# Retiming the W1 preparation and early loads, and moving the first chunk's split remainders into a PSUM bank

A Trainium2 kernel in raw Bass, reviewed for correctness before it was run.

## The reference

~~~python
import numpy as np
import jax
import jax.numpy as jnp
def _softmax(x, axis=-1):
    return jax.nn.softmax(x, axis=axis)
def _gelu(x):
    return jax.nn.gelu(x, approximate=True)
def _silu(x):
    return jax.nn.silu(x)
def _sigmoid(x):
    return jax.nn.sigmoid(x)
def _layernorm(x, axis=-1, eps=1e-05):
    m = jnp.mean(x, axis=axis, keepdims=True)
    v = jnp.var(x, axis=axis, keepdims=True)
    return (x - m) / jnp.sqrt(v + eps)
def _scatter_add(tgt, idx, src, axis=0):
    return tgt.at[idx].add(src)
def _segment_sum(src, seg, n):
    return jax.ops.segment_sum(src, seg, n)
kernel_name = 'mk_cond_seq_d2_seqx_r4_0ed798'
def setup_inputs(seed: int=0):
    np.random.seed(seed)
    _w = jnp.asarray
    def _rec_inputs():
        import jax
        import jax.numpy as jnp
        _rk = jax.random.key(seed)
        x = -0.000125 + 0.9999 * jax.random.normal(jax.random.fold_in(_rk, 1), (8, 512, 256), jnp.float32)
        _lenS = 512 - jax.random.randint(jax.random.fold_in(_rk, 7), (8,), 0, max(1, 512 // 4) + 1, jnp.int32)
        _lenS2 = 512 - jax.random.randint(jax.random.fold_in(_rk, 8), (8,), 0, max(1, 512 // 4) + 1, jnp.int32)
        itok_B_0_15 = jax.random.randint(jax.random.fold_in(_rk, 11), (8,), 0, 16, jnp.int32)
        itok_B_34_63 = jax.random.randint(jax.random.fold_in(_rk, 13), (8,), 34, 64, jnp.int32)
        fside_Bx16xSxS_0 = -1.47943e-05 + 1.00017 * jax.random.normal(jax.random.fold_in(_rk, 14), (8, 16, 512, 512), jnp.float32)
        _validS = jnp.arange(512)[None, :] < _lenS[:, None]
        _validS2 = jnp.arange(512)[None, :] < _lenS2[:, None]
        _causal = jnp.tril(jnp.ones((512, 512), dtype=bool))
        mask_Bx1xSxS_bk0 = jnp.logical_not(jnp.broadcast_to(_validS[:, None, None, :], (8, 1, 512, 512)))
        return (x, itok_B_0_15, itok_B_34_63, fside_Bx16xSxS_0, mask_Bx1xSxS_bk0)
    x, itok_B_0_15, itok_B_34_63, fside_Bx16xSxS_0, mask_Bx1xSxS_bk0 = _rec_inputs()
    def _L0_cond_setup():
        import jax, jax.numpy as jnp
        import numpy as np
        B, S, D = (32, 256, 256)
        A = 64
        E = 16
        LN_EPS = 1e-05
        key = jax.random.key(seed)
        ks = jax.random.split(key, 10)
        s = lambda fan_in: 1.0 / np.sqrt(fan_in)
        return {'hidden_states': jax.random.normal(ks[0], (B, S, D), dtype=jnp.float32), 'domain_id': jax.random.randint(ks[1], (B,), 0, E, dtype=jnp.int64), 'down_W': jax.random.uniform(ks[2], (A, D), jnp.float32, -s(D), s(D)), 'down_b': jax.random.uniform(ks[3], (A,), jnp.float32, -s(D), s(D)), 'up_W': jax.random.uniform(ks[4], (D, A), jnp.float32, -s(A), s(A)), 'up_b': jax.random.uniform(ks[5], (D,), jnp.float32, -s(A), s(A)), 'expert_W': jax.random.uniform(ks[6], (E, A, A), jnp.float32, -s(A), s(A)), 'expert_b': jax.random.uniform(ks[7], (E, A), jnp.float32, -s(A), s(A)), 'domain_emb': jax.random.normal(ks[8], (E, A), dtype=jnp.float32), 'ln_gamma': jnp.ones((D,), jnp.float32), 'ln_beta': jnp.zeros((D,), jnp.float32)}
    _L0_cond_all = _L0_cond_setup()
    _L0_cond_in = {k: v for k, v in _L0_cond_all.items() if k in ('down_W', 'down_b', 'up_W', 'up_b', 'expert_W', 'expert_b', 'domain_emb', 'ln_gamma', 'ln_beta')}
    del _L0_cond_all
    def _L1_cond_setup():
        import jax, jax.numpy as jnp
        import numpy as np
        import math
        D_MODEL = 256
        N_HEAD = 16
        HEAD_DIM = D_MODEL // N_HEAD
        D_FF = 1024
        NUM_STEPS = 100.0
        RESCALE = 4000.0
        EPS = 1e-05
        def _sin_emb(t):
            half = D_MODEL // 2
            x = t.astype(jnp.float32) / NUM_STEPS * RESCALE
            freqs = jnp.exp(jnp.arange(half, dtype=jnp.float32) * (-math.log(10000.0) / (half - 1)))
            e = x[:, None] * freqs[None, :]
            return jnp.concatenate([jnp.sin(e), jnp.cos(e)], axis=-1)
        def _ln(x):
            m = jnp.mean(x, axis=-1, keepdims=True)
            v = jnp.var(x, axis=-1, keepdims=True)
            return (x - m) / jnp.sqrt(v + EPS)
        def _gelu2(x):
            return x * jax.nn.sigmoid(1.702 * x)
        key = jax.random.key(seed)
        ks = jax.random.split(key, 24)
        B, S, D, F = (4, 128, D_MODEL, D_FF)
        std = 0.02
        inp = {'src': jax.random.normal(ks[0], (B, S, D), dtype=jnp.float32), 'src_mask': jax.random.randint(ks[1], (B, 1, S, S), 0, 2).astype(bool), 'timestep': jax.random.randint(ks[2], (B,), 0, 100, dtype=jnp.int32), 'attention_bias': jax.random.normal(ks[3], (B, N_HEAD, S, S), dtype=jnp.float32), 'W_ada': jax.random.normal(ks[4], (D, 2 * D), dtype=jnp.float32) * std, 'b_ada': jnp.zeros((2 * D,), dtype=jnp.float32), 'Wq': jax.random.normal(ks[5], (D, D), dtype=jnp.float32) * std, 'bq': jnp.zeros((D,), dtype=jnp.float32), 'Wk': jax.random.normal(ks[6], (D, D), dtype=jnp.float32) * std, 'bk': jnp.zeros((D,), dtype=jnp.float32), 'Wv': jax.random.normal(ks[7], (D, D), dtype=jnp.float32) * std, 'bv': jnp.zeros((D,), dtype=jnp.float32), 'Wo': jax.random.normal(ks[8], (D, D), dtype=jnp.float32) * std, 'bo': jnp.zeros((D,), dtype=jnp.float32), 'W1': jax.random.normal(ks[9], (D, F), dtype=jnp.float32) * std, 'b1': jnp.zeros((F,), dtype=jnp.float32), 'W2': jax.random.normal(ks[10], (F, D), dtype=jnp.float32) * std, 'b2': jnp.zeros((D,), dtype=jnp.float32), 'g2': jnp.ones((D,), dtype=jnp.float32), 'beta2': jnp.zeros((D,), dtype=jnp.float32)}
        return inp
    _L1_cond_all = _L1_cond_setup()
    _L1_cond_in = {k: v for k, v in _L1_cond_all.items() if k in ('W_ada', 'b_ada', 'Wq', 'bq', 'Wk', 'bk', 'Wv', 'bv', 'Wo', 'bo', 'W1', 'b1', 'W2', 'b2', 'g2', 'beta2')}
    del _L1_cond_all
    return {'x': x, 'itok_B_0_15': itok_B_0_15, 'itok_B_34_63': itok_B_34_63, 'fside_Bx16xSxS_0': fside_Bx16xSxS_0, 'mask_Bx1xSxS_bk0': mask_Bx1xSxS_bk0, 'L0_cond_down_W': _L0_cond_in['down_W'], 'L0_cond_down_b': _L0_cond_in['down_b'], 'L0_cond_up_W': _L0_cond_in['up_W'], 'L0_cond_up_b': _L0_cond_in['up_b'], 'L0_cond_expert_W': _L0_cond_in['expert_W'], 'L0_cond_expert_b': _L0_cond_in['expert_b'], 'L0_cond_domain_emb': _L0_cond_in['domain_emb'], 'L0_cond_ln_gamma': _L0_cond_in['ln_gamma'], 'L0_cond_ln_beta': _L0_cond_in['ln_beta'], 'L1_cond_W_ada': _L1_cond_in['W_ada'], 'L1_cond_b_ada': _L1_cond_in['b_ada'], 'L1_cond_Wq': _L1_cond_in['Wq'], 'L1_cond_bq': _L1_cond_in['bq'], 'L1_cond_Wk': _L1_cond_in['Wk'], 'L1_cond_bk': _L1_cond_in['bk'], 'L1_cond_Wv': _L1_cond_in['Wv'], 'L1_cond_bv': _L1_cond_in['bv'], 'L1_cond_Wo': _L1_cond_in['Wo'], 'L1_cond_bo': _L1_cond_in['bo'], 'L1_cond_W1': _L1_cond_in['W1'], 'L1_cond_b1': _L1_cond_in['b1'], 'L1_cond_W2': _L1_cond_in['W2'], 'L1_cond_b2': _L1_cond_in['b2'], 'L1_cond_g2': _L1_cond_in['g2'], 'L1_cond_beta2': _L1_cond_in['beta2']}
def reference(x, itok_B_0_15, itok_B_34_63, fside_Bx16xSxS_0, mask_Bx1xSxS_bk0, L0_cond_down_W, L0_cond_down_b, L0_cond_up_W, L0_cond_up_b, L0_cond_expert_W, L0_cond_expert_b, L0_cond_domain_emb, L0_cond_ln_gamma, L0_cond_ln_beta, L1_cond_W_ada, L1_cond_b_ada, L1_cond_Wq, L1_cond_bq, L1_cond_Wk, L1_cond_bk, L1_cond_Wv, L1_cond_bv, L1_cond_Wo, L1_cond_bo, L1_cond_W1, L1_cond_b1, L1_cond_W2, L1_cond_b2, L1_cond_g2, L1_cond_beta2):
    import jax
    import jax.numpy as jnp
    def _L0_cond_ref(hidden_states, domain_id, down_W, down_b, up_W, up_b, expert_W, expert_b, domain_emb, ln_gamma, ln_beta):
        import jax, jax.numpy as jnp
        import numpy as np
        B, S, D = (32, 256, 256)
        A = 64
        E = 16
        LN_EPS = 1e-05
        residual = hidden_states
        hidden = jnp.einsum('bsd,ad->bsa', hidden_states, down_W) + down_b
        hidden = jax.nn.gelu(hidden, approximate=False)
        valid = (domain_id >= 0) & (domain_id < E)
        idx = jnp.clip(domain_id, 0, E - 1)
        Wsel = expert_W[idx]
        bsel = expert_b[idx]
        expert_out = jnp.einsum('bsa,boa->bso', hidden, Wsel) + bsel[:, None, :]
        domain_output = jnp.where(valid[:, None, None], expert_out, hidden)
        hidden = domain_output + domain_emb[idx][:, None, :]
        hidden = jnp.einsum('bsa,da->bsd', hidden, up_W) + up_b
        x = hidden + residual
        mu = jnp.mean(x, axis=-1, keepdims=True)
        var = jnp.mean(jnp.square(x - mu), axis=-1, keepdims=True)
        return (x - mu) * jax.lax.rsqrt(var + LN_EPS) * ln_gamma + ln_beta
    def _L1_cond_ref(src, src_mask, timestep, attention_bias, W_ada, b_ada, Wq, bq, Wk, bk, Wv, bv, Wo, bo, W1, b1, W2, b2, g2, beta2):
        import jax, jax.numpy as jnp
        import numpy as np
        import math
        D_MODEL = 256
        N_HEAD = 16
        HEAD_DIM = D_MODEL // N_HEAD
        D_FF = 1024
        NUM_STEPS = 100.0
        RESCALE = 4000.0
        EPS = 1e-05
        def _sin_emb(t):
            half = D_MODEL // 2
            x = t.astype(jnp.float32) / NUM_STEPS * RESCALE
            freqs = jnp.exp(jnp.arange(half, dtype=jnp.float32) * (-math.log(10000.0) / (half - 1)))
            e = x[:, None] * freqs[None, :]
            return jnp.concatenate([jnp.sin(e), jnp.cos(e)], axis=-1)
        def _ln(x):
            m = jnp.mean(x, axis=-1, keepdims=True)
            v = jnp.var(x, axis=-1, keepdims=True)
            return (x - m) / jnp.sqrt(v + EPS)
        def _gelu2(x):
            return x * jax.nn.sigmoid(1.702 * x)
        B, S, D = src.shape
        emb = jax.nn.silu(_sin_emb(timestep)) @ W_ada + b_ada
        scale, shift = jnp.split(emb[:, None, :], 2, axis=-1)
        x = _ln(src) * (1.0 + scale) + shift
        q = (x @ Wq + bq).reshape(B, S, N_HEAD, HEAD_DIM).transpose(0, 2, 1, 3)
        k = (x @ Wk + bk).reshape(B, S, N_HEAD, HEAD_DIM).transpose(0, 2, 1, 3)
        v = (x @ Wv + bv).reshape(B, S, N_HEAD, HEAD_DIM).transpose(0, 2, 1, 3)
        scores = jnp.einsum('bhqd,bhkd->bhqk', q / math.sqrt(HEAD_DIM), k)
        scores = scores + attention_bias
        scores = jnp.where(src_mask, -jnp.inf, scores.astype(jnp.float32))
        probs = jax.nn.softmax(scores, axis=-1).astype(v.dtype)
        ctx = jnp.einsum('bhqk,bhkd->bhqd', probs, v)
        ctx = ctx.transpose(0, 2, 1, 3).reshape(B, S, D)
        x = x + (ctx @ Wo + bo)
        h = _ln(x) * g2 + beta2
        ff = _gelu2(h @ W1 + b1) @ W2 + b2
        return x + ff
    x = _L0_cond_ref(x, itok_B_0_15, L0_cond_down_W, L0_cond_down_b, L0_cond_up_W, L0_cond_up_b, L0_cond_expert_W, L0_cond_expert_b, L0_cond_domain_emb, L0_cond_ln_gamma, L0_cond_ln_beta)
    x = _L1_cond_ref(x, mask_Bx1xSxS_bk0, itok_B_34_63, fside_Bx16xSxS_0, L1_cond_W_ada, L1_cond_b_ada, L1_cond_Wq, L1_cond_bq, L1_cond_Wk, L1_cond_bk, L1_cond_Wv, L1_cond_bv, L1_cond_Wo, L1_cond_bo, L1_cond_W1, L1_cond_b1, L1_cond_W2, L1_cond_b2, L1_cond_g2, L1_cond_beta2)
    return x
_drawn_inputs = setup_inputs
def setup_inputs(seed=0):
    import zlib
    import numpy as np
    out = dict(_drawn_inputs(seed))
    spreads = {'L0_cond_ln_gamma': (1.0, 0.2),
     'L0_cond_ln_beta': (0.0, 0.1),
     'L1_cond_b_ada': (0.0, 0.1),
     'L1_cond_bq': (0.0, 0.8),
     'L1_cond_bk': (0.0, 0.8),
     'L1_cond_bv': (0.0, 0.268),
     'L1_cond_bo': (0.0, 0.1),
     'L1_cond_b1': (0.0, 0.1),
     'L1_cond_b2': (0.0, 0.1),
     'L1_cond_g2': (1.0, 0.6),
     'L1_cond_beta2': (0.0, 0.684)}
    factors = {'fside_Bx16xSxS_0': 8.0, 'L0_cond_down_b': 8.0, 'L1_cond_Wq': 8.0, 'L1_cond_Wk': 8.0}
    for name, (base, spread) in spreads.items():
        noise = np.random.default_rng([zlib.crc32(name.encode()), seed]).standard_normal(out[name].shape)
        drawn = base * np.exp(spread * noise) if base else spread * noise
        out[name] = jnp.asarray(drawn.astype(out[name].dtype))
    for name, factor in factors.items():
        out[name] = (out[name] * factor).astype(out[name].dtype)
    return out
~~~

## The kernel before

This version passed the check below.

Parts that the change does not touch are left out, as marked.

~~~python
from contextlib import ExitStack
import numpy as np
import concourse.bass as bass
from concourse import mybir
F32 = mybir.dt.float32
BF16 = mybir.dt.bfloat16
I32 = mybir.dt.int32
U8 = mybir.dt.uint8
ALU = mybir.AluOpType
ACT = mybir.ActivationFunctionType
P = 128
B, S, D = 8, 512, 256
H, HD = 16, 16
A, E = 64, 16
F = 1024
EPS = 1e-5
CH = 256
NCH = B * S // CH
CT = D // P
FT = F // P
GH = 4
NG = H // GH
TI = 2 * H
TG = 2 * GH
KT = S // P
LAG = 3
PARTS = dict(q=(0, 1, 2, 0, 1, 2, 0, 1), k=(1, 2, 0, 2, 0, 1, 0, 1))
NB = 8
XR = 4
MASKED = 1e30
BIG = 3.0e38
K_SLOTS = 5
DVE_MOVES = (9, 11, 12, 14, 16, 18, 21, 24, 25, 26, 28)
LAST_DVE_MOVES = DVE_MOVES + (30,)
RUNS = [(0, 3, 1), (48, 3, 2), (96, 2, 0)]
PE_AT = dict(up=0.3, v=(1.0, 2.0), q=(8.6, 10.0), xt1=13.0, k=(15.6, 16.3), down=21.6,
             pv=(13.6, 21.6, 29.6, 5.6), spread=(22.3, 6.3))
ACT_AT = dict(q=(11.0, 12.3), widen=(18.3, 2.3), spread=(23.6, 7.0), k=(17.0, 18.0), xT1=14.0, gelu=26.6)
DVE_AT = dict(x1=1.6, st0=2.3, mv0=2.6, v=3.0, n1=4.0, n2=6.3, st1=7.0, mv1=7.6, m1=8.3, m2=10.6, q=(11.6, 13.0),
              k=(17.6, 18.6), recip=(17.6, 1.6), ctx=(24.6, 8.6))
SP_AT = dict(tail=1.0, x=3.0, q=13.6, stack=(17.0, 19.0, 26.0), mask=12.0, mod=12.3, xt=27.0, k=19.6,
             keys=(20.3, 22.0, 27.0))
POOL_AT = dict(rs0=6, rs1=8, xs=10, mask=16, rs2=16)
MID = dict(wo=(21.0, 21.6), x2=22.6, st2=23.6, mv2=24.3, copy=25.0, hn=27.0, ht=28.6)
FIRST_AT = dict(k_hi=3.6, rest=(1.3, 5.0), mid=(2.3, 6.6), low=(3.3, 7.6))
EXPERTS_AT = dict(turn=9.6, spread=11.6, fold=(15.0, 20.0, 25.0), copy=(17.0, 22.3, 27.3))
DVE_FIRST = dict(x1=4.6, st0=5.0, mv0=5.3, n1=6.6, n2=8.0, st1=8.6, mv1=9.0, m1=9.6, m2=10.6)
FFN = dict(hT=30.0, w1=(3.0, 4.0, 8.0, 9.0, 13.0, 13.6, 17.6, 18.3), tanh=(5.0, 9.6, 14.3, 19.0),
           gate=(6.0, 10.3, 15.3, 19.6), w2=(19.0, 20.0, 23.6, 24.6, 25.6, 26.0, 27.0, 28.0), out=29.6, store=31.0)
W1_AT = dict(sums=(8.0, 9.0, 10.0, 15.0, 15.6, 16.6), scale=(18.6, 20.3), lift=(21.0, 22.0))
GATE = 1.702 / 2
LAST = NCH
VEC = {"bq": 0, "bk": 2, "g2": 4, "beta2": 6, "b1": 8, "down_b": 16, "freq": 17}
TWO_PI = 2 * np.pi
C1 = 6.28125
C2 = float(np.round((TWO_PI - C1) * 2**21) / 2**21)
C3 = float(TWO_PI - C1 - C2)
MAGIC = 1.5 * 2.0**23
PI_IN = 3.1415925
def stages(i):
    return dict(attn=0 <= i < NCH, prev=1 <= i <= NCH, nxt=0 <= i + 1 < NCH, pre=0 <= i + 2 < NCH,
                qv=0 <= i + 1 < NCH, down=i % 2 == 1 and 0 <= i + 3 < NCH)
def mid_at(m):
    at = MID
    if m == NCH - 2:
        at = dict(wo=(10.0, 10.3), x2=11.6, st2=12.3, mv2=13.3, copy=14.0, hn=16.0, ht=17.3)
    if m == NCH - 1:
        at = dict(wo=(9.6, 10.0), x2=10.3, st2=10.6, mv2=11.0, copy=11.3, hn=12.0, ht=12.3)
    return absolute(at, m + 1)
def ffn_at(f):
    at, i = dict(FFN, hT=FFN["hT"] - TI), f + 2
    if f == NCH - 3:
        at = dict(at, w1=(0.3, 1.0, 2.0, 3.0, 5.0, 5.3, 10.6, 11.0), tanh=(2.3, 4.3, 7.0, 12.3),
# ... lines 74 to 109 left out
def build(nc, x, x_t, t_tok, e_tok, bias, mask, downT, upT, up_b, experts, gamma, beta,
# ... lines 111 to 116 left out
    def dram(name, shape, dt):
        return nc.dram_tensor(name, shape, dt, kind="Internal").ap()
# ... lines 119 to 123 left out
    with ExitStack() as ctx:
        def sb(name, shape, dt=F32):
            return ctx.enter_context(nc.sbuf_tensor(name, shape, dt))
        def ps(name):
            return ctx.enter_context(nc.psum_tensor(name, [P, 512], F32))
        def sem(name):
            return ctx.enter_context(nc.semaphore(name))
# ... lines 131 to 210 left out
        tp = [ps("tp0"), ps("tp1")]
        pv = ps("pv")
        la, lb, lc = ps("la"), ps("lb"), ps("lc")
        def norm_bank(a):
            return sc[0] if a == 1 else la
        def q_bank(c):
            return tp[0] if c == 0 else lb
        def v_bank(c):
            return lc if c == 0 else lb
        def k_bank(c):
            return sc[1] if c == 1 else lb
        def early_bank(what, m):
            return {("k0", 0): tp[0], ("k1", 0): pv, ("q0", 0): tp[1],
                    ("k0", 1): la, ("k1", 1): pv, ("q0", 1): tp[0]}[what, m]
        k_first = ctxn[:, :, :].rearrange("p c t -> p (c t)")
        q_first = rin
        q_picked = pt1[:, 0:GH * CH].rearrange("p (h t) -> p h t", h=GH)
        k_rest = hT
        def rows_out(a):
            return {0: outb[:, :].rearrange("p (j n) -> p j n", j=2), 1: hn}.get(a, xm)
        def w1_bank(f, p):
            banks = {NCH - 1: (lc, sc[0], sc[1], tp[0]), NCH - 2: (lc, lb, lc, lb), NCH - 3: (lc, lb, lc, lc)}
            return banks.get(f, (lc, lc, lc, lc))[p]
        def w2_rows(f, j):
            return pv[:, 0:D] if f == NCH - 1 and j == 1 else la[:, j * D:(j + 1) * D]
        def w1_fix_bank(half):
            return (lc, la)[half]
        def inverse_bank(ri):
            return sc[0] if ri == 2 * NCH - 1 else pv
        def tanh_of(f, p):
            return mask_f[:, p % 2, :] if f == NCH - 1 else th[:, :]
        names = """
            vec_in down_in ada_in up_in norm_in k_w_in q_w_in v_w_in b2_in wo_in w1_in w2_in expert0_in experts_in
            idx_ready setup_act setup_chain eff0 eff emb_sum emb_ready emb_out turned0 turned spread0
            spread fold_sum folded scaled w1_parts p_w1_sums a_w1_scaled d_w1 mask_in mask_ready masked
            sc_ready smax probs pt_ready copied_v copied_a pv_done x_in x1_in xt_in p_down
            a_gelu p_up d_x1 d_mv0 g_rs0 mod_in d_mv1 g_rs1 d_xm p_xt1 a_xt1 p_q p_k a_q0 a_q1 a_k0 a_k1
            d_qr d_kr d_q d_k p_v d_v g_xs q_out pre_chain mid_chain pool_chain
            d_recip a_wide p_rin a_rin d_ctx p_wo d_x2 a_x2 d_mv2 g_rs2 d_hn p_ht a_hT g_x2 p_w1 a_th d_act
            p_w2 d_out p_w2_half d_out_half out_half_out out_out eff_parts mod0_in zeros gated fold1_sum folded1 xt_second_in v_zero modt_sum modt_ready half_p half_hi half_rest half_mid half_lo k0_first k1_first q0_first q0_picked of_head""".split()
# ... lines 251 to 258 left out
        def _(sp):
# ... lines 260 to 275 left out
            def store_keys(c):
                sp.wait_ge(s["d_k"], c + 1)
                for m in range(2):
                    cols = slice(m * CH, (m + 1) * CH)
# ... lines 280 to 283 left out
            def store_early_keys(c, m):
                if m == 0:
                    sp.wait_ge(s["half_lo"], 2)
                else:
                    sp.wait_ge(s["d_k"], c + 1)
                cols = slice(m * CH, (m + 1) * CH)
                sp.dma_start(k_d[c, m, 0:3].rearrange("n p t -> p n t"), kb[c][:, :, cols]).then_inc(k_out[c % 2][m], 16)
                sp.dma_start(k_d[c, m, 3:5].rearrange("n p t -> p n t"), kb[c][:, 0:2, cols]).then_inc(k_out[c % 2][m], 16)
            def load_queries(i, g):
                wait(sp, s["sc_ready"], TI * (i - 1) + TG * (g + 1))
# ... lines 294 to 354 left out
            for n in (slice(0, 2), slice(2, 3)):
                sp.dma_start(q_d[0, 1, n].rearrange("n p t -> p n t"), qb[:, n, CH:2 * CH]).then_inc(s["q_out"], 16)
            load_mod(1)
            store_early_keys(1, 1)
# ... lines 359 to 364 left out
            load("b2_in", [(b2_r[:, :], b2.to_broadcast([P, D]))])
            sp.wait_ge(s["half_lo"], 1)
            sp.dma_start(q_d[0, 0].rearrange("n p t -> p n t"), qb[:, :, 0:CH]).then_inc(q0_out, 16)
            store_early_keys(0, 0)
            store_early_keys(1, 0)
            load_queries(0, 2)
            load_keys(0, 2)
            load_bias(NB + 2)
            def body(i, attn, prev, nxt, pre, qv, down):
                a, c = i + 2, i + 1
                AT = SP_AT
                def steps(t, at):
                    n = H * i + int(t) // 2 + 5
                    if t % 2 == 0 and NB + 3 <= n < NCH * H:
                        load_bias(n)
                    if i == 0 and t == 14.0:
                        load("w1_in", [(w1_s[:, :, :], w1.rearrange("(c p) n -> p c n", p=P))])
                    if i == 1 and t == 4.0:
                        load("w2_in", [(w2_s[:, :, :], w2.rearrange("(c p) n -> p c n", p=P))])
                    if i == 0 and t == 19.6:
                        load_keys(0, 0)
                    if attn and t == (13.0 if i == 0 else AT["tail"]):
                        load_queries(i, NG - 1)
                        if i % 2 == 0:
                            load_keys(i // 2, NG - 1)
                    if pre and a + 1 < NCH and t == AT["x"]:
                        load_x(a + 1)
                    if qv and t == AT["q"]:
                        store_queries(c)
                    if nxt and t in AT["stack"]:
                        load_queries(i + 1, AT["stack"].index(t))
                    if nxt and t == AT["mask"]:
                        load_mask(i + 1)
# ... lines 398 to 403 left out
                    if nxt and i % 2 == 1 and t in AT["keys"]:
                        load_keys((i + 1) // 2, AT["keys"].index(t))
                    for f in range(max(0, i - 2), min(i, NCH)):
                        when = ffn_at(f)
# ... lines 408 to 425 left out
        def _(pool):
            count = [0]
            def link(ins):
                count[0] += 1
                ins.then_inc(s["pool_chain"], 1)
                pool.wait_ge(s["pool_chain"], count[0])
            link(pool.memset(down_w[:, :, A:P], 0.0))
# ... lines 433 to 437 left out
            def mask_head(i, hh):
# ... lines 439 to 441 left out
                tile = bias_s[:, n % NB, :, :]
                pool.tensor_tensor(tile, mask_f[:, :, :], tile, ALU.subtract).then_inc(s["masked"], 1)
            def mask_half(hh, j):
                pool.wait_ge(bias_in[hh], 16)
                pool.wait_ge(s["mask_ready"], 1)
                tile = bias_s[:, hh, j, :]
                pool.tensor_tensor(tile, mask_f[:, j, :], tile, ALU.subtract).then_inc(s["masked"], 1)
            def convert_mask(i):
                pool.wait_ge(s["mask_in"], 16 * (i + 1))
# ... lines 451 to 482 left out
            ok, bad = sm[:, 2, 0:B], sm[:, 3, 0:B]
            def effective(b0, b1, part):
                n = b1 - b0
                okb = ok[0:A, b0:b1].unsqueeze(2).to_broadcast([A, n, A + 1])
# ... lines 487 to 518 left out
            def body(i, attn, prev, nxt, pre, qv, down):
                a, m = i + 2, i - 1
                AT = POOL_AT
# ... lines 522 to 545 left out
        def _(pe):
# ... lines 547 to 648 left out
            def fold_expert(b, bank, j):
                return pe.matmul(bank[0:A + 1, j * D:(j + 1) * D], ew_t0[:, b, :] if b < 2 else ew_t[:, b - 2, :], up_w, start=True, stop=True)
            def keep_busy(times):
                for n in range(times):
                    pe.matmul(lb[:, 0:2 * P], th[:, 0:P], th[:, 2 * P:4 * P], start=True, stop=True)
            pe.wait_ge(s["zeros"], 1)
            keep_busy(9)
            pe.wait_ge(s["vec_in"], 64)
            pe.wait_ge(s["down_in"], 32)
            adapter_down(0, 0)
            adapter_down(0, 1)
            put_rows(0)
            keep_busy(3)
            pe.wait_ge(s["eff0"], 1)
            turn_experts(0, 2, pv, "turned0")
            pe.wait_ge(s["up_in"], 32)
            pe.wait_ge(s["spread0"], 1)
            fold_expert(0, tp[1], 0).then_inc(s["fold_sum"], 1)
            pe.wait_ge(s["folded"], 1)
            adapter_up(0)
            fold_expert(1, sc[1], 0).then_inc(s["fold1_sum"], 1)
            put_rows(1)
            adapter_up(1)
            embedding()
            adapter_down(1, 0)
            adapter_down(1, 1)
            keep_busy(7)
            turn_modulation()
            turn_rows(0)
            turn_rows(1)
            early_parts(0)
            early_parts(1)
            def body(i, attn, prev, nxt, pre, qv, down):
                a, c = i + 2, i + 1
                AT = PE_AT
                def norm_steps(t):
                    if pre and t == AT["up"]:
                        wait(pe, s["a_xt1"], a)
                        wait(pe, s["d_out"], i - 2)
                        if i == 0:
                            pe.wait_ge(s["d_k"], 1)
                        if i == 2:
                            pe.wait_ge(s["d_w1"], 2)
                        adapter_up(a)
                    if qv and t in AT["q"]:
                        if t == AT["q"][0]:
                            pe.wait_ge(s["d_v"], 1 if i == 0 else c + 1)
                        queries(c, AT["q"].index(t))
                    if i == 0 and t == EXPERTS_AT["turn"]:
                        pe.wait_ge(s["eff"], 2)
                        pe.wait_ge(s["d_v"], 2)
                        turn_experts(2, B, lc, "turned")
                    if i == 0 and t in EXPERTS_AT["fold"]:
                        fold_late(EXPERTS_AT["fold"].index(t))
                    if i == 0 and t == 3.0:
                        pe.wait_ge(s["d_q"], 1)
                    if i == 0 and t in (4.0, 5.0):
                        if t == 4.0:
                            pe.wait_ge(s["v_w_in"], 48)
                            pe.wait_ge(s["d_k"], 2)
                        values(1, int(t) - 4)
                    if i == 0 and t in (6.0, 6.6):
                        values(0, (6.0, 6.6).index(t))
                    if qv and i > 0 and t in AT["v"]:
                        if t == AT["v"][0]:
                            pe.wait_ge(s["a_xt1"], c + 1)
                            pe.wait_ge(s["d_k"], c + 1)
                            pe.wait_ge(s["d_v"], c)
                            wait(pe, s["a_hT"], i - 1)
                        values(c, AT["v"].index(t))
                    if pre and t in AT["k"]:
                        if t == AT["k"][0]:
                            pe.wait_ge(s["a_xt1"], a + 1)
                            pe.wait_ge(s["d_q"], c + 1)
                        keys(a, AT["k"].index(t))
                    if pre and t == AT["xt1"]:
                        turn_rows(a)
                def shift_sums(half, piece):
                    cols = slice(half * 512, (half + 1) * 512)
                    if piece > 0:
                        last = pe.matmul(w1_fix_bank(half)[:, :], shift_w[:, piece - 1, :], w1_s[:, piece - 1, cols],
                                         start=False, stop=(piece == CT))
                        if piece == CT:
                            last.then_inc(s["p_w1_sums"], 1)
                        return
                    if half == 0:
# ... lines 735 to 742 left out
                def ffn_steps(f, at):
                    when = ffn_at(f)
                    if at in when["w1"]:
# ... lines 746 to 752 left out
                        if ft % 2 == 0 and w1_bank(f, p) is lb:
                            pe.wait_ge(s["d_q"], NCH)
                            pe.wait_ge(s["d_k"], NCH)
                            pe.wait_ge(s["d_act"], 4 * f + p - 1)
                        h = w1_bank(f, p)[:, (ft % 2) * CH:(ft % 2 + 1) * CH]
# ... lines 758 to 779 left out
                def mid_steps(m, at):
                    when = mid_at(m)
                    if at in when["wo"]:
                        j = when["wo"].index(at)
                        if j == 0:
                            pe.wait_ge(s["d_ctx"], 2 * m + 2)
                            pe.wait_ge(s["d_k"], min(a + 1, NCH))
                            pe.wait_ge(s["d_q"], min(c + 1, NCH))
                            wait(pe, s["a_hT"], m)
# ... lines 789 to 876 left out
        def _(act):
# ... lines 878 to 885 left out
            def copy_rows(a):
# ... lines 887 to 897 left out
                act.copy(xT1[a % 2][:, :, :].rearrange("p c n -> p (c n)"), norm_bank(a)[:, :]
                         ).then_inc(s["a_xt1"], 1)
            def queries(c, part):
                if part == 0:
                    act.wait_ge(s["p_q"], c + 1)
# ... lines 903 to 909 left out
                else:
                    act.wait_ge(s["d_qr"], c + 1)
                    act.copy(qb[:, 1, :], q_bank(c)[:, :]).then_inc(s["a_q1"], 1)
            def keys(c, part):
                if part == 0:
                    act.wait_ge(s["p_k"], c + 1)
# ... lines 916 to 922 left out
                else:
                    act.wait_ge(s["d_kr"], c + 1)
                    act.copy(kb[c % 2][:, 1, :], k_bank(c)[:, :]).then_inc(s["a_k1"], 1)
            def early_part(what, part):
                bank = early_bank(what, 1)[:, 0:CH]
                dst = (qb if what == "q0" else kb[int(what[1])])[:, part, CH:2 * CH]
                u = ("k0", "k1").index(what) + 1 if what != "q0" else 1
                if part == 0 and what == "q0":
                    act.wait_ge(s["p_q"], 1)
                    act.activation(dst, bank, ACT.Identity, bias=nbq[:, 1:2]).then_inc(s["a_q0"], 1)
                elif part == 0:
                    act.wait_ge(s["p_k"], u)
                    act.activation(dst, bank, ACT.Identity, bias=vec[:, VEC["bk"] + 1:VEC["bk"] + 2]
                                   ).then_inc(s["a_k0"], 1)
                elif what == "q0":
                    act.wait_ge(s["d_qr"], 1)
                    act.copy(dst, bank).then_inc(s["a_q1"], 1)
                else:
                    act.wait_ge(s["d_kr"], u)
                    act.copy(dst, bank).then_inc(s["a_k1"], 1)
            def first_part(u, part):
                if part == 0 and u == 2:
                    act.wait_ge(s["k1_first"], 1)
                if part == 1:
                    act.wait_ge(s["half_rest"], u)
                if u == 1:
                    ins = act.copy(qb[:, part, 0:CH], q_first[:, :])
                else:
                    src = k_rest if part else k_first.rearrange("p (c t) -> p c t", c=2)
                    for c in range(2):
                        ins = act.copy(kb[c][:, part, 0:CH], src[:, c, :])
                ins.then_inc(s["half_mid" if part else "half_hi"], 1)
            def load(sem_name, pairs):
                for dst, src in pairs:
                    act.dma_start(dst, src).then_inc(s[sem_name], 16)
            act.wait_ge(s["pool_chain"], 1)
            for b in range(2):
                act.copy(v_all[b][:, :, :], down_w[:, 0, A:A + 1].unsqueeze(2).to_broadcast(
                    [P, KT, HD + 2 * HD * H])).then_inc(s["v_zero"], 1)
            act.wait_ge(s["vec_in"], 64)
            load("norm_in", [(gamma_r[:, :], gamma.to_broadcast([P, D])), (beta_r[:, :], beta.to_broadcast([P, D]))])
            rows = ident[:, :].rearrange("p (d e) -> p e d", e=8)
            for h in range(GH):
                ins = act.activation(rwide[:, 0, HD * h:HD * h + HD], rows[:, h, :], ACT.Identity,
                                     accum_out=of_head[:, h:h + 1])
            ins.then_inc(s["of_head"], 1)
            load("k_w_in", [(wk_s[:, :, :], wk.rearrange("(c p) n -> p c n", p=P))])
            load("q_w_in", [(wq_s[:, :, :], wq.rearrange("(c p) n -> p c n", p=P))])
# ... lines 971 to 973 left out
            act.wait_ge(s["setup_act"], 1)
            act.activation(sm[:, 13, :], sm[:, 12, :], ACT.Exp, scale=-1.0).then_inc(s["setup_act"], 1)
            load("v_w_in", [(wv_s[:, :, :], wv.rearrange("(c p) n -> p c n", p=P)),
                            (bo_r[:, :], bo.to_broadcast([P, D])), (bv_r[:, :], bv.to_broadcast([P, D]))])
# ... lines 978 to 980 left out
            for ft in range(FT):
                ins = act.activation(b1_diag[:, ft, :], ident[:, :], ACT.Identity,
                                     scale=vec[:, VEC["b1"] + ft:VEC["b1"] + ft + 1])
            ins.then_inc(s["w1_parts"], 1)
            act.wait_ge(s["fold1_sum"], 1)
            act.copy(fold[:, 1, :], sc[1][0:A + 1, 0:D]).then_inc(s["folded1"], 1)
            adapter_gelu(1)
            act.wait_ge(s["q_w_in"], 16)
            wqf = wq_s[:, :, :].rearrange("p c n -> p (c n)")
            act.activation(wqf, wqf, ACT.Identity, scale=-0.25).then_inc(s["scaled"], 1)
            act.activation(sm[:, 13, :], sm[:, 12, :], ACT.Exp, scale=-1.0)
            act.wait_ge(s["modt_sum"], 1)
            act.copy(mod_t, lb[:, 0:4 * B]).then_inc(s["modt_ready"], 1)
            copy_rows(0)
            copy_rows(1)
# ... lines 996 to 1009 left out
            def body(i, attn, prev, nxt, pre, qv, down):
                a, c = i + 2, i + 1
                AT = ACT_AT
# ... lines 1013 to 1021 left out
                def ffn_steps(f, at):
# ... lines 1023 to 1028 left out
                    if at in when["tanh"]:
                        p = when["tanh"].index(at)
                        act.wait_ge(s["p_w1"], 4 * f + p + 1)
                        wait(act, s["d_act"], 4 * f + p - (1 if f == NCH - 1 else 0))
                        act.activation(tanh_of(f, p), w1_bank(f, p)[:, :], ACT.Tanh, scale=GATE
                                       ).then_inc(s["a_th"], 1)
                def mid_steps(m, at):
                    if at == mid_at(m)["copy"]:
                        act.wait_ge(s["d_mv2"], m + 1)
                        wait(act, s["d_out"], m - 1)
                        act.copy(x2s[m % 2][:, :], lb[:, :]).then_inc(s["a_x2"], 1)
                def steps(t, at):
                    norm_steps(t)
                    if i == 0 and t == EXPERTS_AT["spread"]:
                        act.wait_ge(s["turned"], 1)
                        act.copy(ew_t[0:A, :, 0:A], lc[0:A, 2 * A:B * A].rearrange("p (b o) -> p b o", o=A)
                                 ).then_inc(s["spread"], 1)
                    if i == 0 and t in FIRST_AT["mid"]:
                        first_part(FIRST_AT["mid"].index(t) + 1, 1)
                    if i == 0 and t == FIRST_AT["k_hi"]:
                        first_part(2, 0)
                    if i == 1 and t in W1_AT["scale"]:
                        ct = W1_AT["scale"].index(t)
                        act.wait_ge(s["p_w1_sums"], 2)
                        act.activation(w1_s[:, ct, :], w1_s[:, ct, :], ACT.Identity,
                                       scale=vec[:, VEC["g2"] + ct:VEC["g2"] + ct + 1]).then_inc(s["a_w1_scaled"], 1)
                    for f in range(max(0, i - 2), min(i, NCH)):
                        ffn_steps(f, at)
                    if i > 0:
                        mid_steps(i - 1, at)
                    for r in range(2):
                        if (prev if r else attn) and t == AT["widen"][r]:
                            ri = 2 * (i - r) + r
                            act.wait_ge(s["d_recip"], ri + 1)
                            wait(act, s["p_rin"], ri)
                            act.copy(rwide[:, :, :].rearrange("p j (h d) -> p j h d", d=HD),
                                     rinv[:, :, :].unsqueeze(3).to_broadcast([P, 2, 8, HD])).then_inc(s["a_wide"], 1)
                        if (prev if r else attn) and t == (4.3 if i == NCH else AT["spread"][r]):
                            ri = 2 * (i - r) + r
                            act.wait_ge(s["p_rin"], ri + 1)
                            wait(act, s["d_ctx"], ri)
                            act.copy(rin[:, :], inverse_bank(ri)[:, CH:2 * CH]).then_inc(s["a_rin"], 1)
                def soften(t):
                    hh, j = t // 2, t % 2
# ... lines 1073 to 1075 left out
                    tile = bias_s[:, (H * i + hh) % NB, j, :]
                    act.activation(tile, tile, ACT.Exp, bias=mx[:, t:t + 1], scale=-1.0,
                                   accum_out=sums[:, j, head_of(hh):head_of(hh) + 1]).then_inc(s["probs"], 1)
                def move(n):
                    act.wait_ge(s["pt_ready"], n + 1)
# ... lines 1081 to 1089 left out
        def _(dve):
            counts = dict(setup_chain=0, pre_chain=0, mid_chain=0)
            def step(chain, ins):
                counts[chain] += 1
                ins.then_inc(s[chain], 1)
            def after(chain):
                wait(dve, s[chain], counts[chain])
            def su(ins):
                step("setup_chain", ins)
                after("setup_chain")
# ... lines 1100 to 1214 left out
            def normalize_again(a):
# ... lines 1216 to 1221 left out
                last.then_inc(s["d_xm"], 1)
            def query_parts(c, part):
                bank = q_bank(c)
                if part == 0:
# ... lines 1226 to 1231 left out
                else:
                    dve.wait_ge(s["a_q1"], c + 1)
                    dve.tensor_tensor(qb[:, 2, :], bank[:, :], qb[:, 1, :], ALU.subtract).then_inc(s["d_q"], 1)
            def key_parts(c, part):
                bank, b = k_bank(c), kb[c % 2]
                if part == 0:
# ... lines 1238 to 1244 left out
                else:
                    dve.wait_ge(s["a_k1"], c + 1)
                    dve.tensor_tensor(b[:, 2, :], bank[:, :], b[:, 1, :], ALU.subtract).then_inc(s["d_k"], 1)
            def early_rest(what):
                bank, u = early_bank(what, 1)[:, 0:CH], 2 if what == "k1" else 1
                hi = (qb if what == "q0" else kb[int(what[1])])[:, 0, CH:2 * CH]
                bias = nbq[:, 1:2] if what == "q0" else vec[:, VEC["bk"] + 1:VEC["bk"] + 2]
                dve.wait_ge(s["a_q0" if what == "q0" else "a_k0"], u)
                dve.scalar_tensor_tensor(out=bank, in0=bank, scalar=bias, in1=hi, op0=ALU.add, op1=ALU.subtract
                                         ).then_inc(s["d_qr" if what == "q0" else "d_kr"], 1)
            def early_low(what):
                bank, u = early_bank(what, 1)[:, 0:CH], 2 if what == "k1" else 1
                b = qb if what == "q0" else kb[int(what[1])]
                dve.wait_ge(s["a_q1" if what == "q0" else "a_k1"], u)
                dve.tensor_tensor(b[:, 2, CH:2 * CH], bank, b[:, 1, CH:2 * CH], ALU.subtract
                                  ).then_inc(s["d_q" if what == "q0" else "d_k"], 1)
            def pick_head(h):
                dve.tensor_scalar(q_picked[:, h, :], early_bank("q0", 0)[:, 0:CH], nbq[:, 0:1], of_head[:, h:h + 1],
                                  ALU.add, ALU.mult).then_inc(s["q0_picked"], 1)
            def first_rest(u):
                dve.wait_ge(s["half_hi"], u)
                if u == 1:
                    ins = dve.tensor_tensor(q_first[:, :], q_first[:, :], qb[:, 0, 0:CH], ALU.subtract)
                else:
                    for c in range(2):
                        ins = dve.tensor_tensor(k_rest[:, c, :], k_first[:, c * CH:(c + 1) * CH], kb[c][:, 0, 0:CH],
                                                ALU.subtract)
                ins.then_inc(s["half_rest"], 1)
            def first_low(u):
                dve.wait_ge(s["half_mid"], u)
                if u == 1:
                    ins = dve.tensor_tensor(qb[:, 2, 0:CH], q_first[:, :], qb[:, 1, 0:CH], ALU.subtract)
                else:
                    for c in range(2):
                        ins = dve.tensor_tensor(kb[c][:, 2, 0:CH], k_rest[:, c, :], kb[c][:, 1, 0:CH], ALU.subtract)
                ins.then_inc(s["half_lo"], 1)
            def values(c):
                b = c // 2
                dve.wait_ge(s["p_v"], c + 1 if c > 1 else 2 - c)
                wait(dve, s["pv_done"], 2 * NG * (b - 1))
                if c in (1, 2):
                    dve.wait_ge(s["v_zero"], b + 1)
                dst = v_all[b % 2][:, 2 * (c % 2):2 * (c % 2) + 2, HD:].rearrange("p j (h e) -> p j h e", e=2 * HD)
                dve.tensor_tensor(dst[:, :, :, 0:HD],
# ... lines 1289 to 1292 left out
            su(dve.memset(h2[A:A + 1, :], 1.0))
            for part in (ew_t0, ew_t):
                su(dve.memset(part[A:A + 1, :, 0:A], 0.0))
                su(dve.memset(part[A:A + 1, :, A:A + 1], 1.0))
            dve.wait_ge(s["vec_in"], 64)
            indices()
# ... lines 1299 to 1338 left out
            def body(i, attn, prev, nxt, pre, qv, down):
                a, c = i + 2, i + 1
                AT = dict(DVE_AT, **DVE_FIRST) if i == 0 else DVE_AT
# ... lines 1342 to 1382 left out
                def mid_steps(m, at):
# ... lines 1384 to 1394 left out
                    if at == when["hn"]:
                        dve.wait_ge(s["g_rs2"], m + 1)
                        dve.wait_ge(s["a_x2"], m + 1)
                        wait(dve, s["p_ht"], m)
                        for j in range(2):
                            last = dve.tensor_scalar(hn[:, j, :], lb[:, j * D:(j + 1) * D], mv2[:, j, 0:1],
                                                     rs2[:, j:j + 1], ALU.subtract, ALU.mult)
                        last.then_inc(s["d_hn"], 1)
                def w1_steps(t):
                    if t in W1_AT["lift"]:
                        half = W1_AT["lift"].index(t)
                        cols = slice(half * 512, (half + 1) * 512)
                        dve.wait_ge(s["p_w1_sums"], half + 1)
                        dve.wait_ge(s["a_w1_scaled"], 2)
                        for ct in range(CT):
                            last = dve.scalar_tensor_tensor(out=w1_s[:, ct, cols], in0=w1_fix_bank(half)[:, :],
                                                            scalar=1.0 / D, in1=w1_s[:, ct, cols], op0=ALU.mult,
                                                            op1=ALU.add)
                        last.then_inc(s["d_w1"], 1)
                def ffn_steps(f, at):
                    when = ffn_at(f)
                    if at in when["gate"]:
                        p = when["gate"].index(at)
                        dve.wait_ge(s["a_th"], 4 * f + p + 1)
                        wait(dve, s["p_w2"], f)
                        dve.scalar_tensor_tensor(out=act_s[:, 2 * p:2 * p + 2, :].rearrange("p c n -> p (c n)"),
                                                 in0=tanh_of(f, p), scalar=1.0, in1=w1_bank(f, p)[:, :], op0=ALU.add,
                                                 op1=ALU.mult).then_inc(s["d_act"], 1)
                    if f == NCH - 1 and at in (when["half"], when["out"]):
                        j = 0 if at == when["half"] else 1
                        if j == 0:
                            dve.wait_ge(s["p_w2_half"], 1)
# ... lines 1427 to 1440 left out
                def invert_sums(r):
                    ri = 2 * (i - r) + r
                    dve.wait_ge(s["probs"], TI * (i - r) + (TI // 2) * (r + 1))
                    wait(dve, s["a_wide"], ri)
                    dve.reciprocal(rinv[:, :, :], sums[:, :, 8 * r:8 * r + 8]).then_inc(s["d_recip"], 1)
                def divide(r):
                    ri = 2 * (i - r) + r
                    dve.wait_ge(s["pv_done"], 2 * ri + 2)
                    dve.wait_ge(s["a_rin"], ri + 1)
                    wait(dve, s["p_wo"], i - r)
                    dve.tensor_tensor(ctxn[:, r, :], pv[:, 0:CH], rin[:, :], ALU.mult).then_inc(s["d_ctx"], 1)
                def steps(t, at):
                    norm_steps(t)
                    if i == 1:
                        w1_steps(t)
                    for r in range(2):
                        if (prev if r else attn) and t == AT["recip"][r]:
                            invert_sums(r)
                        if (prev if r else attn) and t == AT["ctx"][r]:
                            divide(r)
                    if i > 0:
                        mid_steps(i - 1, at)
                    for f in range(max(0, i - 2), min(i, NCH)):
                        ffn_steps(f, at)
                def find_max(t):
                    n = H * i + t // 2
                    dve.wait_ge(s["sc_ready"], TI * i + t + 1)
                    dve.wait_ge(s["masked"], t + 1 if n < NB else n + NB + 1)
                    apart(dve)
                    tile = bias_s[:, n % NB, t % 2, :]
                    dve.tensor_tensor_reduce(out=tile, in0=sc[t % 2][:, :], in1=tile, scale=1.0, scalar=BIG,
                                             op0=ALU.add, op1=ALU.min, accum_out=mx[:, t:t + 1]
                                             ).then_inc(s["smax"], 1)
# ... lines 1474 to 1483 left out
def kernel(**inputs):
# ... lines 1485 to 1529 left out
    for name, a in arrays.items():
        a = np.ascontiguousarray(a)
        feed[f"in_{name}"] = a
        aps[name] = nc.dram_tensor(f"in_{name}", a.shape, mybir.dt.from_np(a.dtype), kind="ExternalInput").ap()
    out = nc.dram_tensor("out_rows", (B * S, D), F32, kind="ExternalOutput").ap()
# ... lines 1535 to 1538 left out
~~~

## The change

The change tightens the pipeline at the start and end of the kernel. The remainders left when the first queries and keys are split into three parts now live in the idle `pv` bank, so `hT` is no longer scratch and `q_first` is no longer overwritten. W1 is scaled and lifted one 512-column half at a time, so the first half need not wait for the second half's sums. The W1 load moves later and the group-0 key load earlier. The last trip inverts and widens its softmax sums sooner, and a few more dummy matmuls keep the tensor engine warm during setup.

~~~diff
--- before.py
+++ after.py
@@ -46,9 +46,9 @@
 EXPERTS_AT = dict(turn=9.6, spread=11.6, fold=(15.0, 20.0, 25.0), copy=(17.0, 22.3, 27.3))
 DVE_FIRST = dict(x1=4.6, st0=5.0, mv0=5.3, n1=6.6, n2=8.0, st1=8.6, mv1=9.0, m1=9.6, m2=10.6)
 FFN = dict(hT=30.0, w1=(3.0, 4.0, 8.0, 9.0, 13.0, 13.6, 17.6, 18.3), tanh=(5.0, 9.6, 14.3, 19.0),
            gate=(6.0, 10.3, 15.3, 19.6), w2=(19.0, 20.0, 23.6, 24.6, 25.6, 26.0, 27.0, 28.0), out=29.6, store=31.0)
-W1_AT = dict(sums=(8.0, 9.0, 10.0, 15.0, 15.6, 16.6), scale=(18.6, 20.3), lift=(21.0, 22.0))
+W1_AT = dict(sums=(8.0, 9.0, 10.0, 15.6, 17.0, 18.0), scale=(11.6, 12.6, 19.6, 20.3), lift=(14.0, 21.6))
 GATE = 1.702 / 2
 LAST = NCH
 VEC = {"bq": 0, "bk": 2, "g2": 4, "beta2": 6, "b1": 8, "down_b": 16, "freq": 17}
 TWO_PI = 2 * np.pi
@@ -224,9 +224,10 @@
                     ("k0", 1): la, ("k1", 1): pv, ("q0", 1): tp[0]}[what, m]
         k_first = ctxn[:, :, :].rearrange("p c t -> p (c t)")
         q_first = rin
         q_picked = pt1[:, 0:GH * CH].rearrange("p (h t) -> p h t", h=GH)
-        k_rest = hT
+        k_rest = pv[:, :].rearrange("p (c t) -> p c t", c=CT)
+        q_rest = pv[:, 0:CH]
         def rows_out(a):
             return {0: outb[:, :].rearrange("p (j n) -> p j n", j=2), 1: hn}.get(a, xm)
         def w1_bank(f, p):
             banks = {NCH - 1: (lc, sc[0], sc[1], tp[0]), NCH - 2: (lc, lb, lc, lb), NCH - 3: (lc, lb, lc, lc)}
@@ -376,13 +377,13 @@
                 def steps(t, at):
                     n = H * i + int(t) // 2 + 5
                     if t % 2 == 0 and NB + 3 <= n < NCH * H:
                         load_bias(n)
-                    if i == 0 and t == 14.0:
+                    if i == 0 and t == 22.0:
                         load("w1_in", [(w1_s[:, :, :], w1.rearrange("(c p) n -> p c n", p=P))])
                     if i == 1 and t == 4.0:
                         load("w2_in", [(w2_s[:, :, :], w2.rearrange("(c p) n -> p c n", p=P))])
-                    if i == 0 and t == 19.6:
+                    if i == 0 and t == 10.0:
                         load_keys(0, 0)
                     if attn and t == (13.0 if i == 0 else AT["tail"]):
                         load_queries(i, NG - 1)
                         if i % 2 == 0:
@@ -657,14 +658,16 @@
             pe.wait_ge(s["down_in"], 32)
             adapter_down(0, 0)
             adapter_down(0, 1)
             put_rows(0)
-            keep_busy(3)
+            keep_busy(5)
             pe.wait_ge(s["eff0"], 1)
             turn_experts(0, 2, pv, "turned0")
+            keep_busy(1)
             pe.wait_ge(s["up_in"], 32)
             pe.wait_ge(s["spread0"], 1)
             fold_expert(0, tp[1], 0).then_inc(s["fold_sum"], 1)
+            keep_busy(1)
             pe.wait_ge(s["folded"], 1)
             adapter_up(0)
             fold_expert(1, sc[1], 0).then_inc(s["fold1_sum"], 1)
             put_rows(1)
@@ -701,8 +704,10 @@
                     if i == 0 and t in EXPERTS_AT["fold"]:
                         fold_late(EXPERTS_AT["fold"].index(t))
                     if i == 0 and t == 3.0:
                         pe.wait_ge(s["d_q"], 1)
+                    if i == 0 and t == PE_AT["pv"][0]:
+                        pe.wait_ge(s["half_lo"], 2)
                     if i == 0 and t in (4.0, 5.0):
                         if t == 4.0:
                             pe.wait_ge(s["v_w_in"], 48)
                             pe.wait_ge(s["d_k"], 2)
@@ -945,9 +950,9 @@
                     act.wait_ge(s["k1_first"], 1)
                 if part == 1:
                     act.wait_ge(s["half_rest"], u)
                 if u == 1:
-                    ins = act.copy(qb[:, part, 0:CH], q_first[:, :])
+                    ins = act.copy(qb[:, part, 0:CH], q_rest if part else q_first[:, :])
                 else:
                     src = k_rest if part else k_first.rearrange("p (c t) -> p c t", c=2)
                     for c in range(2):
                         ins = act.copy(kb[c][:, part, 0:CH], src[:, c, :])
@@ -1047,18 +1052,19 @@
                         first_part(FIRST_AT["mid"].index(t) + 1, 1)
                     if i == 0 and t == FIRST_AT["k_hi"]:
                         first_part(2, 0)
                     if i == 1 and t in W1_AT["scale"]:
-                        ct = W1_AT["scale"].index(t)
-                        act.wait_ge(s["p_w1_sums"], 2)
-                        act.activation(w1_s[:, ct, :], w1_s[:, ct, :], ACT.Identity,
+                        half, ct = divmod(W1_AT["scale"].index(t), CT)
+                        act.wait_ge(s["p_w1_sums"], half + 1)
+                        cols = slice(half * 512, (half + 1) * 512)
+                        act.activation(w1_s[:, ct, cols], w1_s[:, ct, cols], ACT.Identity,
                                        scale=vec[:, VEC["g2"] + ct:VEC["g2"] + ct + 1]).then_inc(s["a_w1_scaled"], 1)
                     for f in range(max(0, i - 2), min(i, NCH)):
                         ffn_steps(f, at)
                     if i > 0:
                         mid_steps(i - 1, at)
                     for r in range(2):
-                        if (prev if r else attn) and t == AT["widen"][r]:
+                        if (prev if r else attn) and t == (1.6 if i == NCH else AT["widen"][r]):
                             ri = 2 * (i - r) + r
                             act.wait_ge(s["d_recip"], ri + 1)
                             wait(act, s["p_rin"], ri)
                             act.copy(rwide[:, :, :].rearrange("p j (h d) -> p j h d", d=HD),
@@ -1263,18 +1269,22 @@
                                   ALU.add, ALU.mult).then_inc(s["q0_picked"], 1)
             def first_rest(u):
                 dve.wait_ge(s["half_hi"], u)
                 if u == 1:
-                    ins = dve.tensor_tensor(q_first[:, :], q_first[:, :], qb[:, 0, 0:CH], ALU.subtract)
+                    dve.wait_ge(s["d_k"], 2)
+                else:
+                    dve.wait_ge(s["half_lo"], 1)
+                if u == 1:
+                    ins = dve.tensor_tensor(q_rest, q_first[:, :], qb[:, 0, 0:CH], ALU.subtract)
                 else:
                     for c in range(2):
                         ins = dve.tensor_tensor(k_rest[:, c, :], k_first[:, c * CH:(c + 1) * CH], kb[c][:, 0, 0:CH],
                                                 ALU.subtract)
                 ins.then_inc(s["half_rest"], 1)
             def first_low(u):
                 dve.wait_ge(s["half_mid"], u)
                 if u == 1:
-                    ins = dve.tensor_tensor(qb[:, 2, 0:CH], q_first[:, :], qb[:, 1, 0:CH], ALU.subtract)
+                    ins = dve.tensor_tensor(qb[:, 2, 0:CH], q_rest, qb[:, 1, 0:CH], ALU.subtract)
                 else:
                     for c in range(2):
                         ins = dve.tensor_tensor(kb[c][:, 2, 0:CH], k_rest[:, c, :], kb[c][:, 1, 0:CH], ALU.subtract)
                 ins.then_inc(s["half_lo"], 1)
@@ -1404,9 +1414,9 @@
                     if t in W1_AT["lift"]:
                         half = W1_AT["lift"].index(t)
                         cols = slice(half * 512, (half + 1) * 512)
                         dve.wait_ge(s["p_w1_sums"], half + 1)
-                        dve.wait_ge(s["a_w1_scaled"], 2)
+                        dve.wait_ge(s["a_w1_scaled"], CT * (half + 1))
                         for ct in range(CT):
                             last = dve.scalar_tensor_tensor(out=w1_s[:, ct, cols], in0=w1_fix_bank(half)[:, :],
                                                             scalar=1.0 / D, in1=w1_s[:, ct, cols], op0=ALU.mult,
                                                             op1=ALU.add)
@@ -1453,9 +1463,9 @@
                     norm_steps(t)
                     if i == 1:
                         w1_steps(t)
                     for r in range(2):
-                        if (prev if r else attn) and t == AT["recip"][r]:
+                        if (prev if r else attn) and t == (1.3 if i == NCH else AT["recip"][r]):
                             invert_sums(r)
                         if (prev if r else attn) and t == AT["ctx"][r]:
                             divide(r)
                     if i > 0:
~~~

## The check

The check is the build for the chip, then a run in the instruction-level simulator with its race detector on. The run must end, and the outputs must be finite and agree with the reference within bounds. The ways it can end:

A. it passes
B. a data race: two accesses to the same memory (SBUF, PSUM or DRAM) that nothing orders, a PSUM bank conflict among them
C. a semaphore race: a wait that different increments can meet, or an increment or clear that is not ordered with a wait and can change what the wait sees
D. deadlock or hang: instructions wait on each other for ever, whether the build finds the cycle, the simulator stops, or the run times out
E. NaN or inf turns up in an output or on the way
F. wrong values: finite, but they differ from the reference by more than the check allows
G. a read of memory that was never written or still holds another tile's data, or an access out of bounds
H. the build refuses the kernel: no space, an operand or instruction that the hardware rules do not allow, or a check of the builder such as low-precision accumulation
I. the chip stops the program with an error

## The review, before the run

**`pv` as scratch (the most intricate part).**
- The earlier tenant is the early key product `("k1", 1): pv`. Its last reader is `early_low("k1")` on DVE, which makes `d_k` 2 after waiting for ACT's `a_k1`.
- `first_rest(1)` now waits `d_k` >= 2 before writing `q_rest`. This is a wait on DVE's own work, so it hangs only if `early_low("k1")` comes after step 1.3 in DVE order. The early calls are in omitted lines, apparently ahead of that step: `FIRST_AT` gives steps only to hi/rest/mid/low, and SP waits for `d_k` in its own setup.
- For the queries, DVE writes (`half_rest` 1), ACT reads (`half_mid` 1), and DVE reads (`half_lo` 1).
- `first_rest(2)` waits `half_lo` >= 1 before overwriting the same columns. That also covers ACT's read, because `first_low(1)` waited for `half_mid`.
- For the keys, the chain is `half_rest` 2, `half_mid` 2, `half_lo` 2. DVE and ACT never hold the bank together.
- The next PE writer is the group-0 PV product at 13.6, and PE now waits `half_lo` >= 2 there. If the omitted step code issued that product before `norm_steps`, order would still hold: PE's scores near step 13 need `smax` counts that DVE reaches only after step 7.6.
- On trip 0, group 3 (5.6) and the second spread (6.3) do not run, since `prev` is false.

**Operands.**
- `pv` is [128, 512] fp32, so `(c t)` with `CT`=2 gives t=256=`CH`.
- DVE writes fp32 to PSUM, which the Trainium skill's PSUM page requires (4-byte dtypes). Each subtraction has at most one PSUM input.
- All visible uses of the remainder were switched: part 1 of `first_part`, `first_rest` and `first_low`. The values are the same fp32 subtractions.
- As `q_first`, `rin` is now read only by `first_part(1, 0)` and `first_rest(1)`, and ACT's overwrite at 23.6 comes long after it consumed `half_rest`.

**W1 by halves.**
- `divmod(index, CT)` over four times gives (0,0), (0,1), (1,0), (1,1).
- ACT waits `p_w1_sums` >= half+1. PE increments it on the last piece of each half, at 10.0 and 18.0, ahead of the scales at 11.6 and 19.6.
- The sums of half 1 read columns 512 to 1023 only, so scaling and lifting half 0 touches nothing they read. The sums still see unscaled W1.
- `a_w1_scaled` now reaches 4. The lifts wait `CT * (half + 1)` = 2 and 4, after scales at 12.6 and 20.3, before lifts at 14.0 and 21.6.
- The FFN has not started on trip 1. `lc` is released earlier than before. `la` is held until 21.6, and `adapter_up` on trip 2 still waits `d_w1` >= 2.
- `la` is first taken at 15.6 instead of 15.0, still after ACT's `xT1` copy at 14.0.

**Loads.**
- W1 is loaded later, at 22.0 on trip 0. It is still one DMA on `w1_in`, and the first read is at step 9 of trip 1.
- `load_keys(0, 0)` now precedes `load_keys(0, 3)`. That would matter with an order-counted shared semaphore. The loader is omitted, but semaphore lists such as `k_out` suggest that the loads do not all share one semaphore. Its DRAM source is stored before `body`, by `store_early_keys(0, 0)` and `(1, 0)`.

**Last trip.**
- Recip at 1.3 waits for all `TI * NCH` probabilities. `soften` uses the body's own `i`, so these finish in trip `NCH-1`.
- Widen at 1.6 follows on ACT. Guards `a_wide` and `p_rin` are unchanged, and no cycle appears. The new times lie on the .0/.3/.6 grid used elsewhere.

**`keep_busy`.** The extra calls write `lb` and read the zeroed `th`. They fall between the existing `keep_busy(3)` and `keep_busy(7)` sites, before `adapter_up(0)`. Nothing visible places a live result in `lb` there.

**Least trust.** The reuse of `pv`, because the DVE setup order and the full list of early `pv` users are in omitted lines. Next is the reordered key load.

Chances: A 82%, B 6%, C 2%, D 5%, E 1%, F 2%, G 1%, H 1%, I 0%.
Forecast: A

## The result

The version passed the check.

## An earlier try

An earlier version of this change failed with a data race:

~~~text
RaceCondition: Single-core race (core 0)
WRITE(pv) without proper synchronization with prior op READ(pv) which is DVE instruction #84, but this WRITE is only synchronized with DVE instructions through #80.
Prior Instruction I-13022 : DVE TensorTensor wait:S[a_k1]>=2 out=[dt.bfloat16@kb1_set+1280:[[1536, 128], [1, 256]]] in=[dt.float32@pv_set:[[512, 128], [1, 256]], dt.bfloat16@kb1_set+768:[[1536, 128], [1, 256]]] op=AluOpType.subtract  update:S[d_k]++1
Current Instruction I-13028 : DVE TensorTensor wait:S[half_hi]>=1 out=[dt.float32@pv_set:[[512, 128], [1, 256]]] in=[dt.float32@rin_set:[[256, 128], [1, 256]], dt.bfloat16@qb_set:[[1536, 128], [1, 256]]] op=AluOpType.subtract  update:S[half_rest]++1
~~~

From that version to this one:

~~~diff
--- before.py
+++ after.py
@@ -1264,18 +1264,22 @@
                 dve.wait_ge(s["a_q1" if what == "q0" else "a_k1"], u)
                 dve.tensor_tensor(b[:, 2, CH:2 * CH], bank, b[:, 1, CH:2 * CH], ALU.subtract
                                   ).then_inc(s["d_q" if what == "q0" else "d_k"], 1)
             def pick_head(h):
                 dve.tensor_scalar(q_picked[:, h, :], early_bank("q0", 0)[:, 0:CH], nbq[:, 0:1], of_head[:, h:h + 1],
                                   ALU.add, ALU.mult).then_inc(s["q0_picked"], 1)
             def first_rest(u):
                 dve.wait_ge(s["half_hi"], u)
                 if u == 1:
+                    dve.wait_ge(s["d_k"], 2)
+                else:
+                    dve.wait_ge(s["half_lo"], 1)
+                if u == 1:
                     ins = dve.tensor_tensor(q_rest, q_first[:, :], qb[:, 0, 0:CH], ALU.subtract)
                 else:
                     for c in range(2):
                         ins = dve.tensor_tensor(k_rest[:, c, :], k_first[:, c * CH:(c + 1) * CH], kb[c][:, 0, 0:CH],
                                                 ALU.subtract)
                 ins.then_inc(s["half_rest"], 1)
             def first_low(u):
                 dve.wait_ge(s["half_mid"], u)
                 if u == 1:
~~~

## Which parts matter

Each of these was run through the same check:

- the change without its part at lines 949 to 1053 (from `ins = act.copy(qb[:, part, 0:CH], q_first[:, :])`) of the kernel before: was refused by the build ("IndexError: index 2 for dimension 1 is out of range [0, 2) for [128, 2, 1024]. Note bass does not support negative indexing. /   line 103, in each_iteration: body(i, **stages(i)) /   line 1091, in body: each_slot(i, t, steps, lambda: move(n) if (attn if t >= LAG else prev) and on_act(n) else None,")
- the change without its part at lines 1060 to 1267 (from `if (prev if r else attn) and t == AT["widen"][r]:`) of the kernel before: passed the check
- the change without its part at lines 1276 to 1457 (from `ins = dve.tensor_tensor(qb[:, 2, 0:CH], q_first[:, :], qb[:, 1, 0:CH],`) of the kernel before: failed with a data race ("RaceCondition: Single-core race (core 0) / READ(w1_s) without proper synchronization with prior op WRITE(w1_s) which is Activation instruction #159, but this READ is only synchronized with Activation instructions through #157. / Prior Instruction I-10309 : ACT Activation wait:S[p_w1_sums]>=2 out=[dt.float32@w1_s_set+512:[[2048, 128], [1, 512]]] in=[dt.float32@w1_s_set+512:[[2048, 128], [1, 512]], 0, dt.float32@vec_set+4:[[18, 128], [1, 1]], 0] func=ActivationFunctionType.Identity  update:S[a_w1_scaled]++1")

## Why

The version passes. The earlier try and the left-out runs decide some of the risky places and leave others open.

**First write of the queries' remainder into `pv`.** The tenant before it is the early key product, since `("k1", 1): pv`. Its last reader is `early_low("k1")`, a DVE subtract that increments `d_k`. The next writer, `first_rest(1)`, is also on DVE.

The earlier try had the move to `pv` but waited only on `half_hi`. It failed: "this WRITE is only synchronized with DVE instructions through #80", while the read was #84. Program order on one engine did not count as order.

The passing version adds `dve.wait_ge(s["d_k"], 2)`. `early_low("k0")` makes the count 1 and `early_low("k1")` makes it 2. A wait for 1 could be met by `k0` alone and would not cover the reported read (not run).

**Handing `pv` back and forth.** DVE writes and raises `half_rest`. ACT waits for it, copies and raises `half_mid`. DVE waits for that, subtracts and raises `half_lo`.

`first_rest(2)` writes the same columns again, now behind `dve.wait_ge(s["half_lo"], 1)`. The run without lines 1060 to 1267 had neither new wait in `first_rest`, kept `k_rest` in `pv`, and reported no race. Something else therefore ordered `first_rest(2)` after the reads of `first_low(1)` in that run. What it was is not visible. The `half_lo` wait states the order, but it is not shown to be necessary.

PE's `pe.wait_ge(s["half_lo"], 2)` before the group-0 product in `pv` was left out in none of the runs shown, so its necessity is not tested either.

**Values of the first queries' remainder.** `first_rest(1)` writes `q_rest`, and `first_part(1, 1)` and `first_low(1)` read it, so the three agree.

The same left-out run put the remainder back in `q_first`, while ACT and `first_low(1)` still read `pv[:, 0:CH]`. By the visible code those columns hold the leftover of `k1`. The middle and low parts of that half of chunk 0's queries were then wrong, and the check still passed. The passing result therefore does not prove these parts. That the three use one buffer has to be read from the code.

**W1 in halves.** The scale list now has four times, and `divmod(W1_AT["scale"].index(t), CT)` turns them into (0,0), (0,1), (1,0), (1,1). Without that part the old code took the index as `ct`, and the build refused 2 on an axis of 2. That run stopped there, so it says nothing about the `q_rest` edit in the same part.

Each scale increments `a_w1_scaled`, so the count reaches 4. The lift waits for `CT * (half + 1)`, which is 2 and then 4.

With the old constant 2 restored, a read of `w1_s` raced with the ACT write at offset 512. That write is row 0 of the second half. The message does not print the reader. By the code it is the lift of half 1, because two increments from half 0 already satisfy 2. The same left-out part also put `first_low(1)` back on `q_first`. The run stopped at the race, before the comparison, so it says nothing about what that edit does to the values.

**Sums against scaling.** ACT scales half 0 before PE has summed half 1. The sums slice `cols` by half, and ACT waits for `half + 1`, so the columns are disjoint. The pass agrees.

**The rest.** The earlier recip passes without the earlier widen: the run with the old widen time and the new recip time passed. The reordered key load, the later W1 load and the extra `keep_busy` calls passed together with other edits. None was run alone.

## On a chip

The pass shows that the simulator's race detector found the accesses to `pv` and `w1_s` ordered; it does not show that the extra `keep_busy` calls or the new times make the kernel faster. The Trainium skill's TensorE page says that the array clock depends on recent activity in a free-running window, so that gain has to be measured on a chip. No chip run is shown.

## The review in hindsight

The forecast was right, and the review put the least trust where the earlier try had failed. The deciding step was following `pv` from `early_low("k1")` to `first_rest(1)` and finding `d_k` >= 2 between them. The W1 counts were also worked out with the right numbers: "`a_w1_scaled` now reaches 4. The lifts wait `CT * (half + 1)` = 2 and 4". The left-out run shows that the old constant races.

One small gap remains. The review gives the `d_k` wait as the order before the write and then weighs it as a possible hang ("This is a wait on DVE's own work, so it hangs only if…"). It does not say that the check needs this wait, although writer and reader share an engine. The earlier try shows that it does.

The review also credits the `half_lo` >= 1 wait with ordering `first_rest(2)`. That is a correct reading of the code. A run without the wait reported no race, however, so other ordering also exists.

## What to carry to other kernels

When a scratch value moves into a buffer with an earlier tenant, find that tenant's last accesses on every engine and check that a semaphore wait or an explicit drain orders each of them before the new write, even one on the same engine as the new writer (a matmul after another matmul of the same row tile apart). When one step is split into several, recount every threshold and index derived from it: a constant that meant "all done" can be met by the first half. A passing comparison does not prove small correction terms, so check by name that writer and readers use the same buffer.
